# A change to a kernel

A Trainium2 kernel in raw Bass. Each change is traced through the code before it is run; then its result is given, and at the end why.

## The inputs

From the reference program:

~~~python
kernel_name = 'mk_macaron_d1_jaxref_r2_974712'
_drawn_inputs = setup_inputs
def setup_inputs(seed: int=0):
    np.random.seed(seed)
    _w = jnp.asarray
    def _L0_attn_setup():
        import jax, jax.numpy as jnp
        import numpy as np
        B, S, DIM, H = (2, 1024, 512, 16)
        D = DIM // H
        def _xavier(key, shape):
            a = float(np.sqrt(6.0 / (shape[0] + shape[1])))
            return jax.random.uniform(key, shape, minval=-a, maxval=a, dtype=jnp.float32)
        def _split_heads(t):
            b, s, _ = t.shape
            return t.reshape(b, s, H, D).transpose(0, 2, 1, 3).reshape(b * H, s, D)
        key = jax.random.key(seed)
        ks = jax.random.split(key, 8)
        x = jax.random.normal(ks[0], (B, S, DIM), dtype=jnp.float32)
        Wq = _xavier(ks[1], (DIM, DIM))
        Wk = _xavier(ks[2], (DIM, DIM))
        Wv = _xavier(ks[3], (DIM, DIM))
        Wo = _xavier(ks[4], (DIM, DIM))
        bq = jax.random.normal(ks[5], (DIM,), dtype=jnp.float32) * 0.02
        bk = jax.random.normal(ks[6], (DIM,), dtype=jnp.float32) * 0.02
        bv = jax.random.normal(ks[7], (DIM,), dtype=jnp.float32) * 0.02
        bo = jnp.zeros((DIM,), dtype=jnp.float32)
        return {'x': x, 'Wq': Wq, 'bq': bq, 'Wk': Wk, 'bk': bk, 'Wv': Wv, 'bv': bv, 'Wo': Wo, 'bo': bo}
    _L0_attn_in = _L0_attn_setup()
    def _L0_ffn_setup():
        import jax, jax.numpy as jnp
        import numpy as np
        B, S, D, E, H, K = (64, 1024, 512, 32, 2048, 8)
        key = jax.random.key(seed)
        k0, k1, k2, k3 = jax.random.split(key, 4)
        x = jax.random.normal(k0, (B, S, D), jnp.float32)
        gate_w = jax.random.normal(k1, (E, D), jnp.float32) * (1.0 / np.sqrt(D))
        gate_b = jnp.zeros((E,), jnp.float32)
        w1 = jax.random.normal(k2, (E, D + 1, H), jnp.float32) * (1.0 / np.sqrt(D + 1))
        w2 = jax.random.normal(k3, (E, H + 1, D), jnp.float32) * (1.0 / np.sqrt(H + 1))
        return {'x': x, 'gate_w': gate_w, 'gate_b': gate_b, 'w1': w1, 'w2': w2}
    _L0_ffn_in = _L0_ffn_setup()
    _d = {'L0_attn_x': _L0_attn_in['x'], 'L0_attn_Wq': _L0_attn_in['Wq'], 'L0_attn_bq': _L0_attn_in['bq'], 'L0_attn_Wk': _L0_attn_in['Wk'], 'L0_attn_bk': _L0_attn_in['bk'], 'L0_attn_Wv': _L0_attn_in['Wv'], 'L0_attn_bv': _L0_attn_in['bv'], 'L0_attn_Wo': _L0_attn_in['Wo'], 'L0_attn_bo': _L0_attn_in['bo'], 'L0_ffn_gate_w': _L0_ffn_in['gate_w'], 'L0_ffn_gate_b': _L0_ffn_in['gate_b'], 'L0_ffn_w1': _L0_ffn_in['w1'], 'L0_ffn_w2': _L0_ffn_in['w2']}
    _x0 = _d['L0_attn_x']
    _d['L0_attn_x'] = jax.random.normal(jax.random.fold_in(jax.random.key(seed), 1), (8, 1024, 512), dtype=_x0.dtype)
    del _x0
    return _d
def setup_inputs(seed=0):
    import zlib
    import numpy as np
    out = dict(_drawn_inputs(seed))
    spreads = {'L0_attn_bo': (0.0, 0.1), 'L0_ffn_gate_b': (0.0, 2.0)}
    factors = {'L0_attn_bq': 64.0, 'L0_attn_bk': 64.0, 'L0_attn_bv': 2.881}
    for name, (base, spread) in spreads.items():
        noise = np.random.default_rng([zlib.crc32(name.encode()), seed]).standard_normal(out[name].shape)
        drawn = base * np.exp(spread * noise) if base else spread * noise
        out[name] = jnp.asarray(drawn.astype(out[name].dtype))
    for name, factor in factors.items():
        out[name] = (out[name] * factor).astype(out[name].dtype)
    return out
~~~

## The kernel

This version passes the check below. Parts that the changes do not touch are left out, as marked.

~~~python
import concourse.bass as bass
from concourse import mybir
from contextlib import ExitStack
class Engine:
    def __init__(self, eng):
        self.eng, self.met = eng, {}
    def wait_ge(self, sem, value):
        if value > self.met.get(id(sem), 0):
            self.eng.wait_ge(sem, value)
            self.met[id(sem)] = value
    def dma_start(self, out, in_):
        return self.eng.dma_start(out, in_)
def macaron_block(nc, x, Wq, bq, Wk, bk, Wv, bv, Wo, bo, gate_w, gate_b, w1, w2, out):
# ... lines 14 to 18 left out
    B, S, D, E, H = 8, 1024, 512, 32, 2048
    NT = B * S // 128
# ... lines 21 to 23 left out
    pd = nc.dram_tensor("p_scratch", (NT, 128, 3, D), F).ap()
    x2d = nc.dram_tensor("x2_scratch", (B, S, D), F).ap()
# ... lines 26 to 29 left out
    with ctx:
# ... lines 31 to 35 left out
        ps = ctx.enter_context(nc.psum_tensor("ps", [128, 8, 512], F))
# ... lines 37 to 57 left out
        IDN, TRI = a.take(128), a.take(128)
        tri_at = a.at
        a.take(256)
        GT = a.take(128).rearrange("p (k e) -> p k e", k=4)
        BK, BO = a.take(512), a.take(512)
        SM = a.take(384)
# ... lines 64 to 91 left out
        KH, KL, ATH, ATL = (halves(f"s{i}", wo_at + 512 * i, 512) for i in range(4))
# ... lines 93 to 103 left out
        X2, AT = s.take(512), s.take(512)
        PB += [s.take(1536).rearrange("p (u n) -> p u n", u=3) for _ in range(2)]
        QT, KT = s.take(512), s.take(512)
        ST = s.take(2048).rearrange("p (r n) -> p r n", r=4)
        XT3A = [s.take(512).rearrange("p (k t) -> p k t", k=4) for _ in range(2)]
        L = [at(xs_at, 1024), s.take(1024)]
        assert s.at == 4 * SLOT
        n3 = Area(hid_at)
        NX = 13
        XN3 = [n3.take(512) for _ in range(NX)]
        KV = [n3.take(128) for _ in range(2)]
        XT3 = [n3.take(512).rearrange("p (k t) -> p k t", k=4) for _ in range(2)]
        XT3 += XT3A
# ... lines 117 to 125 left out
        TILES = [[XLA[n // 4][:, n % 4, :] for n in range(4 * NX4)], XN3]
# ... lines 127 to 132 left out
        RS = [SM[:, 52 + i:53 + i] for i in range(4)]
        NHALF = SM[:, 56:57]
        GB = SM[:, 57:58]
# ... lines 136 to 144 left out
        VEG, RSG, NMG = ([SM[:, p + 4 * i:p + 4 + 4 * i] for i in range(2)] for p in (128, 136, 144))
        STD = SM[:, 160:224]
        BVT = SM[:, 224:228]
        SX2 = [SM[:, 228 + i:229 + i] for i in range(2)]
        SQ2 = [SM[:, 230 + i:231 + i] for i in range(2)]
# ... lines 150 to 167 left out
        s_max, s_rep, s_nmx, s_ne, s_exp, s_rsum, s_wt, s_mtr, s_mt, s_mtok, s_pr3, s_mend, s_mg = (
            sem(n) for n in ("s_max", "s_rep", "s_nmx", "s_ne", "s_exp", "s_rsum", "s_wt", "s_mtr", "s_mt", "s_mtok",
                             "s_pr3", "s_mend", "s_mg"))
# ... lines 171 to 178 left out
        s_eb, s_qb, s_qe, s_ke, s_v, s_ktT, s_kt, s_qtT, s_qt, s_S, s_st, s_av, s_at = (sem(n) for n in (
            "s_eb", "s_qb", "s_qe", "s_ke", "s_v", "s_ktT", "s_kt", "s_qtT", "s_qt", "s_S", "s_st", "s_av", "s_at"))
        s_kh, s_kl, s_after, s_ath, s_atl, s_woh, s_wol = (sem(n) for n in (
            "s_kh", "s_kl", "s_after", "s_ath", "s_atl", "s_woh", "s_wol"))
        s_upto, s_pr, s_red, s_rcp, s_qn, s_kv, s_kva, s_nm = (sem(n) for n in (
            "s_upto", "s_pr", "s_red", "s_rcp", "s_qn", "s_kv", "s_kva", "s_nm"))
        s_op, s_x2, s_x2sq, s_x2ve, s_x2rs, s_x2n, s_g3T, s_xt3, s_lg3, s_L3, s_fin, s_fout = (
            sem(n) for n in ("s_op", "s_x2", "s_x2sq", "s_x2ve", "s_x2rs", "s_x2n", "s_g3T", "s_xt3", "s_lg3",
                             "s_L3", "s_fin", "s_fout"))
# ... lines 188 to 190 left out
        before = {}
# ... lines 192 to 201 left out
        def logged(m):
            return m // 4 * 4
        def quad(b):
            return slice(32 * (b % 4), 32 * (b % 4) + 32)
        def h4(t):
            return t.rearrange("p (g n) -> p g n", g=4)
# ... lines 208 to 212 left out
        def mm(o, l, r, start, stop):
            return nc.tensor.matmul(o, l, r, start=start, stop=stop, skip_group_check=True)
# ... lines 215 to 218 left out
        def tt(o, p, q, op):
            return nc.vector.tensor_tensor(o, p, q, op)
        def consts_pool(pool):
            n = 0
            for o, v in ((IDN, 0.0), (TRI, 1.0), (HALF, 0.5), (NHALF, -0.5), (MG[:, :, 256:280], 0.0)):
# ... lines 224 to 232 left out
            select(TRI, [[1, 128]], -1, 0, ALU.is_ge, 0.0)
# ... lines 234 to 242 left out
        def hidden_pool(pool, p):
# ... lines 244 to 247 left out
            else:
                pool.wait_ge(s_mtok, 16)
# ... lines 250 to 256 left out
        def consts_act(act):
            act.wait_ge(s_cst, 7)
            nc.scalar.copy(UPTO, TRI).then_inc(s_tri, 1)
            nc.scalar.activation(AFTER, TRI, ACT.Identity, scale=-1.0, bias=1.0).then_inc(s_tri, 1)
        def topk_max(dve, e):
            R_ = quad(e % 8)
            if e < 8:
                dve.wait_ge(s_L4, 2 * e + 2)
            else:
                dve.wait_ge(s_L3, 8 * (e - 8) + 8)
            nc.vector.max(T8[R_, :], L[e // 8][R_, :]).then_inc(s_max, 1)
        def topk_replace(dve, e):
            R_, b, m = quad(e % 8), e % 8, e // 8
            dve.wait_ge(s_max, e + 1)
            nc.vector.match_replace(M[m][R_, b // 4, :], T8[R_, :], L[e // 8][R_, :], LOWEST).then_inc(s_rep, 1)
            nc.vector.tensor_scalar(NMX[R_, :], T8[R_, 0:1], -1.0, None, ALU.mult).then_inc(s_nmx, 1)
        def topk_mask(dve, e):
            R_, b, m = quad(e % 8), e % 8, e // 8
            W = M[m][R_, b // 4, :]
            dve.wait_ge(s_rep, e + 1)
            tt(W, L[e // 8][R_, :], W, ALU.not_equal).then_inc(s_ne, 1)
        def topk_exp(act, e):
            R_ = quad(e % 8)
            act.wait_ge(s_nmx, e + 1)
            act.wait_ge(s_ne, e + 1)
            nc.scalar.activation(L[e // 8][R_, :], L[e // 8][R_, :], ACT.Exp, bias=NMX[R_, :], accum_out=SUM[R_, :]).then_inc(s_exp, 1)
        def topk_weights(dve, e):
            R_, b, m = quad(e % 8), e % 8, e // 8
            W = M[m][R_, b // 4, :]
            dve.wait_ge(s_exp, e + 1)
            nc.vector.reciprocal(RSUM[R_, :], SUM[R_, :]).then_inc(s_rsum, 1)
            dve.wait_ge(s_rsum, e + 1)
            nc.vector.scalar_tensor_tensor(out=W, in0=L[e // 8][R_, :], scalar=RSUM[R_, :], in1=W, op0=ALU.mult,
                                           op1=ALU.mult).then_inc(s_wt, 1)
        def merge_transpose_pe(pe, e, k):
            b, m = e % 8, e // 8
            q = 32 * (b % 4)
            pe.wait_ge(s_wt, e + 1)
            for c in range(8):
                t = nc.tensor.transpose(ps[:, k, 32 * c:32 * c + 32],
                                        M[m][q:q + 32, b // 4, 128 * c:128 * c + 128], IDN[q:q + 32, q:q + 32])
            t.then_inc(s_mtr, 1)
        def merge_transpose_act(act, e, k):
            act.wait_ge(s_mtr, e + 1)
            act.wait_ge(s_mtok, e)
            nc.scalar.copy(MT, ps[:, k, 0:256].rearrange("p (c e) -> p c e", c=8)).then_inc(s_mt, 1)
        def merge_tokens_pe(pe, e, k):
            b, m = e % 8, e // 8
            pe.wait_ge(s_mt, e + 1)
            for h in range(2):
                for c in range(4):
                    t = mm(ps[32 * c:32 * c + 32, k, :], MT[:, 4 * h + c, :],
                           TILES[m][(8 * b + 4 * h + c) % len(TILES[m])], h == 0, h == 1)
            t.then_inc(s_mtok, 1)
        def merge_tokens_act(act, e, k):
            act.wait_ge(s_mtok, e + 1)
            act.wait_ge(s_mend, e)
            nc.scalar.copy(PR3[e // 8], ps[:, k, :]).then_inc(s_pr3, 1)
        def merge_end_pe(pe, e, k):
            pe.wait_ge(s_pr3, e + 1)
            for j in range(4):
                t = nc.tensor.transpose(ps[:, k, 128 * j:128 * j + 128],
                                        PR3[e // 8].rearrange("p (c k) -> p k c", k=4)[:, j, :], IDN[:, :])
            t.then_inc(s_mend, 1)
        def merge_end_dve(dve, e, k):
            dve.wait_ge(s_mend, e + 1)
            if e >= 8:
                dve.wait_ge(s_used, 4 * E - 2)
            nc.vector.tensor_reduce(
                MG[:, :, 0:256].rearrange("p k (e b) -> p k e b", b=8)[:, :, :, e % 8],
                ps[:, k, :].rearrange("p (k q e) -> p k e q", k=4, q=4), AX.X, ALU.add).then_inc(s_mg, 1)
        def gate_sp(sp):
# ... lines 329 to 337 left out
            for g in range(NG + 1):
# ... lines 339 to 342 left out
                for b in batch(g, 5):
                    for n in (2 * b + NX4, 2 * b + 1 + NX4):
                        if n < NG:
                            sp.wait_ge(s_mtok, b + 1)
# ... lines 347 to 349 left out
        def gate_pe(pe):
# ... lines 351 to 356 left out
            for g in range(-2, NG + 5):
                for b in batch(g, 6):
                    pe.wait_ge(s_mg, b)
                    merge_end_pe(pe, b, 7)
# ... lines 361 to 370 left out
                if 0 <= g - 1 < NG:
# ... lines 372 to 376 left out
                    for j in range(4):
                        t = mm(ps[q:q + 32, 4, :], GT[:, j, :], XT4[h % 3][:, j, :], j == 0, j == 3)
                    t.then_inc(s_lg4, 1)
                for b in batch(g, 4):
                    pe.wait_ge(s_mt, b)
                    merge_transpose_pe(pe, b, 5)
                for b in batch(g, 5):
                    pe.wait_ge(s_pr3, b)
                    merge_tokens_pe(pe, b, 6)
        def gate_act(act):
            act.wait_ge(s_gwT, 1)
            nc.scalar.copy(GT, ps[:, 0, 0:128].rearrange("p (k e) -> p k e", k=4)).then_inc(s_gt, 1)
            for g in range(-2, NG + 5):
                for j in range(4):
                    n = 4 * g + j
                    if 0 <= g < NG and not xt4_on_dve(n):
# ... lines 393 to 395 left out
                        nc.scalar.copy(XT4[g % 3][:, :, 128 * j:128 * j + 128],
                                       ps[:, n % 4, :].rearrange("p (k t) -> p k t", k=4)).then_inc(s_xt4a, 1)
                    if 0 <= g + 1 < NG:
                        h = g + 1
                        act.wait_ge(s_nm4, h + 1)
                        nc.scalar.activation(XLA[h % NX4][:, j, :], XLA[h % NX4][:, j, :], ACT.Identity,
                                             bias=NMG[h % 2][:, j:j + 1],
                                             scale=RSG[h % 2][:, j:j + 1]).then_inc(s_norm, 1)
                if 0 <= g - 1 < NG:
# ... lines 405 to 410 left out
                    nc.scalar.activation(L[0][q:q + 32, 512 * i:512 * i + 512], ps[q:q + 32, 4, :], ACT.Identity,
                                         bias=GB[q:q + 32, :]).then_inc(s_L4, 1)
                for b in batch(g, 4):
                    merge_transpose_act(act, b, 5)
                for b in batch(g, 5):
                    merge_tokens_act(act, b, 6)
                for b in batch(g, 3):
                    topk_exp(act, b)
        def gate_dve(dve):
            for g in range(-2, NG + 5):
                if 0 <= g + 1 < NG:
# ... lines 422 to 424 left out
                    nc.vector.scalar_tensor_tensor(out=NMG[h % 2], in0=MVG[h % 2][:, :, 0], scalar=-1.0,
                                                   in1=RSG[h % 2], op0=ALU.mult, op1=ALU.mult).then_inc(s_nm4, 1)
# ... lines 427 to 437 left out
                for b in batch(g, 4):
                    topk_weights(dve, b)
                for b in batch(g, 6):
                    merge_end_dve(dve, b, 7)
# ... lines 442 to 449 left out
                for b in batch(g, 3):
                    topk_max(dve, b)
                    topk_replace(dve, b)
                    topk_mask(dve, b)
        def gate_pool(pool):
            pool.wait_ge(s_cst, 7)
            for g in range(NG):
# ... lines 457 to 460 left out
                nc.gpsimd.tensor_tensor(STD[:, 4 * g:4 * g + 4], VEG[g % 2], HALF.broadcast_to([128, 4]),
                                        ALU.pow).then_inc(s_std, 1)
                pool.wait_ge(s_std, g + 1)
                nc.gpsimd.tensor_tensor(RSG[g % 2], VEG[g % 2], NHALF.broadcast_to([128, 4]), ALU.pow).then_inc(s_rs4, 1)
# ... lines 465 to 489 left out
        def load_weight(sp, m):
            if m < 2:
                sp.wait_ge(s_mg, 8)
# ... lines 493 to 496 left out
        def load_xg(sp, h):
            sp.wait_ge(s_mtok, 4)
# ... lines 499 to 525 left out
        def experts_pe(pe, p):
            pe.wait_ge(d_b1, 64 * p + 64)
            pe.wait_ge(s_mg, 8 * p + 8)
            for e in range(E):
                x, g = E * p + e, 4 * (E * p + e)
                pe.wait_ge(s_hg, x)
                for j in range(4):
                    r = 32 * j + e
                    mm(ps[32 * j:32 * j + 32, 0, :], IDN[:, r:r + 1].broadcast_to([128, 32]), B1, True, False)
                for kt in range(4):
# ... lines 536 to 538 left out
                    for j in range(4):
                        t = mm(ps[32 * j:32 * j + 32, 0, :], MG[:, kt, 8 * e:8 * e + 32],
# ... lines 541 to 559 left out
                for j in range(4):
# ... lines 561 to 563 left out
                    for q in range(4):
                        t = mm(ps[32 * q:32 * q + 32, k, :], HT[e % 4][:, 128 * q + 32 * j:128 * q + 32 * j + 32],
# ... lines 566 to 575 left out
        def scatter_pe(pe, p, G):
            pe.wait_ge(s_selc, 17)
            pe.wait_ge(s_pt, 8 * p + G + 1)
            for half in range(2):
                off = 128 * half + 28 - 4 * G
                t = mm(ps[:, 6 + half, :], SEL[:, off:off + 128], PT[G % 2], G == 0, G == 7)
            t.then_inc(s_sel, 1)
        def experts_act(act, p):
            for e in range(E):
# ... lines 585 to 595 left out
                if e % 4 == 3:
                    act.wait_ge(s_used, 4 * x + 4)
                    act.wait_ge(s_sel, 8 * p + G - 1)
                    nc.scalar.copy(PT[G % 2], ps[:, 4 + G % 2, :]).then_inc(s_pt, 1)
# ... lines 600 to 603 left out
        def experts_dve(dve, p):
# ... lines 605 to 623 left out
            for h in range(2):
                tt(O[:, h, :], ps[:, 6 + h, :], B2, ALU.add).then_inc(s_o, 1)
        def weights_pe(pe):
# ... lines 627 to 638 left out
            for g in range(4):
                t = mm(ps[:, 2, :], BVT[:, g:g + 1].broadcast_to([128, 128]), WO[:, g, :], g == 0, g == 3)
            t.then_inc(s_bo, 1)
        def weights_act(act):
            act.wait_ge(d_xts[0], 16 * 6)
            for u in range(16):
                m, kt = u // 4, u % 4
                act.wait_ge(s_wT, u + 1)
                nc.scalar.copy(WTH[m][:, kt, :] if m < 3 else WO[:, kt, :], ps[:, 2 + u % 2, :]).then_inc(s_wth, 1)
        def weights_dve(dve):
            for u in range(12):
                m, kt = u // 4, u % 4
                dve.wait_ge(s_wth, u + 1)
                tt(WTL[m][:, kt, :], ps[:, 2 + u % 2, :], WTH[m][:, kt, :].bitcast(F), ALU.subtract).then_inc(s_wtl, 1)
            dve.wait_ge(s_bo, 1)
            tt(BO, ps[:, 2, :], BO, ALU.add).then_inc(s_bo2, 1)
        def split_act(act, t):
# ... lines 656 to 658 left out
            nc.scalar.copy(XTH[t % 2], XG[h % 2][:, :, 128 * (t % 4):128 * (t % 4) + 128]).then_inc(s_xsh, 1)
        def split_dve(dve, t):
# ... lines 661 to 663 left out
            tt(XTL[t % 2], XG[h % 2][:, :, 128 * (t % 4):128 * (t % 4) + 128], XTH[t % 2].bitcast(F),
               ALU.subtract).then_inc(s_xsl, 1)
        def ahead_pe(pe, t):
# ... lines 667 to 669 left out
            for u in range(3):
# ... lines 671 to 677 left out
                for j in range(4):
                    mm(ps[:, 2 + q % 2, :], XTH[t % 2][:, j, :], WTH[u][:, j, :], j == 0, False)
                    mm(ps[:, 2 + q % 2, :], XTH[t % 2][:, j, :], WTL[u][:, j, :], False, False)
                    t_ = mm(ps[:, 2 + q % 2, :], XTL[t % 2][:, j, :], WTH[u][:, j, :], False, j == 3)
# ... lines 682 to 686 left out
        def ahead_act(act, t):
# ... lines 688 to 692 left out
            for u in range(2):
                q = 3 * t + u
                act.wait_ge(s_pu, q + 1)
                nc.scalar.activation(PST[t % 2][:, u, :], ps[:, 2 + q % 2, :], ACT.Identity,
                                     scale=STD[:, t:t + 1]).then_inc(s_pea, 1)
        def ahead_dve(dve, t):
# ... lines 699 to 703 left out
            nc.vector.tensor_scalar(PST[t % 2][:, 2, :], ps[:, 2 + q % 2, :], STD[:, t:t + 1], None,
                                    ALU.mult).then_inc(s_ped, 1)
        def center_dve(dve):
# ... lines 707 to 712 left out
            for h in range(2):
                dve.wait_ge(s_oag, h + 1)
                nc.vector.tensor_scalar(OC[h], O[:, h, :], MV[h][:, 0:1], 0.5, ALU.subtract, ALU.mult).then_inc(s_oc, 1)
            ahead_dve(dve, NT - 1)
            for h in range(2):
                dve.wait_ge(s_och, h + 1)
                tt(OCL[h], ps[:, 4 + h, :].rearrange("p (k t) -> p k t", k=4), OCH[h].bitcast(F),
# ... lines 720 to 725 left out
        def center_act(act):
            for h in range(2):
                act.wait_ge(s_ocT, h + 1)
                nc.scalar.copy(OCH[h], ps[:, 4 + h, :].rearrange("p (k t) -> p k t", k=4)).then_inc(s_och, 1)
        def outer_pe(pe, v):
# ... lines 731 to 733 left out
            for k in range(4):
                mm(ps[:, v % 2, :], OCH[h][:, k, :], WTH[u][:, k, :], k == 0, False)
                mm(ps[:, v % 2, :], OCH[h][:, k, :], WTL[u][:, k, :], False, False)
                t = mm(ps[:, v % 2, :], OCL[h][:, k, :], WTH[u][:, k, :], False, k == 3)
            t.then_inc(s_ow, 1)
        def outer_act(act, v):
            act.wait_ge(s_ow, v + 1)
            nc.scalar.copy(OW[v], ps[:, v % 2, :]).then_inc(s_os, 1)
# ... lines 742 to 747 left out
            for u in range(3):
                sp.wait_ge(s_os, 3 * h + u + 1)
                for b in range(4 * h, 4 * h + 4):
                    sp.dma_start(OS[b][32 * u:32 * u + 32, :], OW[3 * h + u][quad(b), :]).then_inc(d_os[h], 16)
        def attention_sp(sp):
            def load_x1(n):
                sp.dma_start(X1[n % 4], xs[n]).then_inc(d_x1[n % 4], 16)
            def load_p(n):
                sp.wait_ge(d_pst[n % 2], 16 * (n // 2 + 1))
                sp.dma_start(PB[n % 4], pd[n]).then_inc(d_pb[n % 4], 16)
            def load_m(b):
                for u in range(4):
                    sp.dma_start(MS[b % 2][32 * u:32 * u + 32, :], M[0][quad(b), b // 4, :]).then_inc(d_ms[b % 2], 16)
            sp.wait_ge(s_used, 4 * E - 3)
            load_m(0)
            load_x1(0)
            load_m(1)
            for n in range(1, 4):
                load_x1(n)
            sp.wait_ge(s_used, 4 * E - 2)
            load_p(0)
            load_p(1)
            sp.wait_ge(s_used, 4 * E - 1)
            load_p(2)
            load_p(3)
            for h in range(2):
                outer_sp(sp, h)
            for n in range(-2, NT + 2):
                if 4 <= n + 3 < NT:
                    sp.wait_ge(s_x2, n)
                    load_x1(n + 3)
                if 0 <= n - 1 < NT:
                    sp.wait_ge(s_x2, n)
                    sp.dma_start(x2s[n - 1], X2).then_inc(d_x2[(n - 1) % 2], 16)
                if 0 <= n and n + 4 < NT:
                    sp.wait_ge(s_av, n + 1)
                    load_p(n + 4)
                m = n + 2
                if 0 <= m < NT and m % 8 == 7 and m // 8 + 2 < B:
                    sp.wait_ge(s_c, m + 1)
                    load_m(m // 8 + 2)
                if n == 1:
                    sp.wait_ge(s_ow, 6)
                    for g in range(4 * E, 4 * E + 3):
                        load_chunk(sp, g)
                if n == NT:
                    sp.wait_ge(s_pr, NT)
                    load_b1(sp)
                    sp.wait_ge(s_av, NT)
                    sp.wait_ge(d_x2[0], 16 * 16)
                    sp.wait_ge(d_x2[1], 16 * 16)
                    load_fx(sp, 0)
                    load_fx(sp, 4)
                if n == NT + 1:
                    sp.wait_ge(s_op, NT)
                    load_chunk(sp, 4 * E + 3)
                    sp.wait_ge(s_x2n, NT)
                    sp.wait_ge(d_x2[1], 16 * (NT // 2))
                    for i in (1, 2, 3, 5, 6):
                        load_fx(sp, i)
            sp.wait_ge(s_mg, 16)
            load_b2(sp)
            load_fx(sp, 7)
            sp.wait_ge(d_x2[0], 16 * (NT // 2))
            sp.wait_ge(d_x2[1], 16 * (NT // 2))
        def attention_pe(pe):
            center_pe(pe)
            for v in range(5):
                outer_pe(pe, v)
            pe.wait_ge(s_tri, 2)
            pe.wait_ge(s_wol, 1)
            for n in range(-2, NT + 9):
                live = 0 <= n < NT
                nxt = 0 <= n + 1 < NT
                c, i = n % 8, n % 4
                gb, done = divmod(n - 10, 8)
                if live and c < 7:
                    pe.wait_ge(s_pr, n + 1)
                    mm(ps[:, 2, :], AFTER, KH, False, False)
                    mm(ps[:, 2, :], AFTER, KL, False, False).then_inc(s_after, 1)
# ... lines 828 to 845 stand in the diff
                            t = mm(ps[32 * r:32 * r + 32, 3, 32 * g:32 * g + 32], PB[i][:, 1, at_:at_ + 32],
                                   PB[i][:, 2, at_:at_ + 32], True, True)
                    t.then_inc(s_kv, 1)
                if live:
                    pe.wait_ge(s_kt, n + 1)
                    pe.wait_ge(s_qt, n + 1)
                    for s_ in (s_x1sq, s_tk, s_tq, s_tv):
                        pe.wait_ge(s_, min(n + 2, NT))
                    for g in range(4):
                        for r in range(4):
                            R_ = slice(32 * r, 32 * r + 32)
                            t = mm(ps[:, 4 + r, 128 * g:128 * g + 128], h4(KT)[R_, g, :], h4(QT)[R_, g, :], True, True)
                            if g == 3:
                                t.then_inc(s_S, 1)
# ... lines 860 to 865 stand in the diff
                    pe.wait_ge(s_atl, n)
                    for g in range(4):
                        t = mm(ps[:, 0, :], h4(ATL)[:, g, :], WOH[:, g, :], False, g == 3)
                    t.then_inc(s_op, 1)
                if nxt:
                    pe.wait_ge(s_pr, n + 1)
                    pe.wait_ge(s_kh, n + 2)
                    mm(ps[:, 2, :], UPTO, KH, (n + 1) % 8 == 0, False)
                    pe.wait_ge(s_kl, n + 2)
                    mm(ps[:, 2, :], UPTO, KL, False, False).then_inc(s_upto, 1)
                if 0 <= n - 2 < NT:
# ... lines 877 to 883 stand in the diff
                    if live:
                        pe.wait_ge(s_st, 4 * n + 4)
                    for s_ in (s_x1sq, s_tk, s_tq, s_tv):
                        pe.wait_ge(s_, n + 2)
                    b = m // 8
                    pe.wait_ge(d_ms[b % 2], 64 * (b // 2 + 1))
                    pe.wait_ge(d_os[b // 4], 16 * 16)
                    for u in range(4):
# ... lines 892 to 904 stand in the diff
                        for g in range(4):
                            for r in range(4):
                                R_ = slice(32 * r, 32 * r + 32)
                                mm(ps[R_, 3, 128 * g:128 * g + 128], KV[c % 2][R_, 32 * g:32 * g + 32],
                                   h4(QT)[R_, g, :], g == 0, False)
                    for g in range(4):
                        for r in range(4):
                            o = ps[32 * r:32 * r + 32, 3, 128 * g:128 * g + 128]
                            t = mm(o, PB[i][:, 2, 128 * g + 32 * r:128 * g + 32 * r + 32],
                                   h4(ST[:, r, :])[:, g, :], c == 0, True)
# ... lines 915 to 935 stand in the diff
            nc.scalar.copy(WOH, WO).then_inc(s_woh, 1)
            for v in range(6):
                outer_act(act, v)
            act.wait_ge(s_bk, 1)
            nc.scalar.activation(BK, BK, ACT.Exp).then_inc(s_eb, 1)
            for n in range(-2, NT + 9):
                live = 0 <= n < NT
                nxt = 0 <= n + 1 < NT
                m = n + 1
                gb, done = divmod(n - 10, 8)
                if nxt:
                    act.wait_ge(s_x1, m + 1)
                    nc.scalar.activation(ps[:, 7, :], X1[m % 4], ACT.Square, bias=SX1[m % 2], scale=-float(D),
                                         accum_out=SQ1[m % 2]).then_inc(s_x1sq, 1)
                if live:
                    act.wait_ge(s_ktT, n + 1)
                    act.wait_ge(s_S, 4 * n)
                    nc.scalar.copy(KT, ps[:, 0, :]).then_inc(s_kt, 1)
                    act.wait_ge(s_qtT, n + 1)
                    act.wait_ge(s_av, n)
                    nc.scalar.copy(QT, ps[:, 1, :]).then_inc(s_qt, 1)
                if nxt:
                    act.wait_ge(s_tk, m + 1)
                    act.wait_ge(s_x1rs, m + 1)
                    nc.scalar.activation(PB[m % 4][:, 1, :], PB[m % 4][:, 1, :], ACT.Exp,
                                         scale=RS[m % 2]).then_inc(s_ke, 1)
                    act.wait_ge(s_ke, m + 1)
                    act.wait_ge(s_wol, 1)
                    act.wait_ge(s_upto, m)
                    act.wait_ge(s_after, kvs(m))
                    nc.scalar.copy(KH, PB[m % 4][:, 1, :]).then_inc(s_kh, 1)
                    act.wait_ge(s_tq, m + 1)
                    nc.scalar.activation(PB[m % 4][:, 0, :], PB[m % 4][:, 0, :], ACT.Exp,
                                         scale=RS[m % 2]).then_inc(s_qe, 1)
                    act.wait_ge(s_tv, m + 1)
                    nc.scalar.activation(PB[m % 4][:, 2, :], PB[m % 4][:, 2, :], ACT.Identity,
                                         scale=RS[m % 2]).then_inc(s_v, 1)
# ... lines 973 to 1000 stand in the diff
                    act.wait_ge(s_lg3, m // 4 + 1)
# ... lines 1002 to 1013 stand in the diff
            tt(WOL, WO, WOH.bitcast(F), ALU.subtract).then_inc(s_wol, 1)
            for n in range(-2, NT + 9):
                live = 0 <= n < NT
                nxt = 0 <= n + 1 < NT
                c = n % 8
                gb, done = divmod(n - 10, 8)
                m = n + 1
                if nxt:
                    dve.wait_ge(s_c, m + 1)
                    dve.wait_ge(d_x1[m % 4], 16 * (m // 4 + 1))
                    nc.vector.scalar_tensor_tensor(out=X1[m % 4], in0=ps[:, 7, :], scalar=0.5, in1=X1[m % 4],
                                                   op0=ALU.mult, op1=ALU.add,
                                                   accum_out=SX1[m % 2]).then_inc(s_x1, 1)
# ... lines 1027 to 1032 stand in the diff
                    if c:
                        dve.wait_ge(s_kva, kvs(n))
# ... lines 1035 to 1046 stand in the diff
                    dve.wait_ge(s_x1b, m + 1)
                    if m:
                        dve.wait_ge(s_x2n, m)
                        dve.wait_ge(d_x2[(m - 1) % 2], 16 * ((m - 1) // 2 + 1))
                    nc.vector.scalar_tensor_tensor(out=X2, in0=ps[:, 0, :], scalar=1.0, in1=X1[m % 4], op0=ALU.mult,
                                                   op1=ALU.add, accum_out=SX2[m % 2]).then_inc(s_x2, 1)
                if nxt:
                    j = (n + 1) % 4
                    dve.wait_ge(s_upto, n + 2)
                    dve.wait_ge(s_qb, n + 2)
                    tt(PR, ps[:, 2, :], PB[j][:, 0, :], ALU.mult).then_inc(s_pr, 1)
                    dve.wait_ge(s_pr, n + 2)
                    nc.vector.tensor_reduce(DEN, PR.rearrange("p (h d) -> p h d", h=16), AX.X, ALU.add).then_inc(s_red, 1)
                    dve.wait_ge(s_red, n + 2)
# ... lines 1061 to 1073 stand in the diff
            for n in range(-2, NT + 2):
                m = n + 1
                if 0 <= m < NT:
                    j = m % 4
                    Q3 = PB[j][:, 0, :].rearrange("p (h d) -> p h d", h=16)
                    pool.wait_ge(s_x1sq, m + 1)
                    pool.wait_ge(s_atl, n)
                    nc.gpsimd.tensor_scalar(VE[m % 2], SQ1[m % 2], 1.0 / D ** 3, EPS, ALU.mult,
                                            ALU.add).then_inc(s_x1ve, 1)
                    pool.wait_ge(s_x1ve, m + 1)
                    for s_ in (s_ke, s_qe, s_v):
                        pool.wait_ge(s_, m - 1)
                    nc.gpsimd.tensor_tensor(RS[m % 2], VE[m % 2], NHALF, ALU.pow).then_inc(s_x1rs, 1)
                    pool.wait_ge(s_kh, m + 1)
                    pool.wait_ge(s_x1rs, m + 1)
                    nc.gpsimd.tensor_tensor(KL, PB[j][:, 1, :], KH.bitcast(F), ALU.subtract).then_inc(s_kl, 1)
                    pool.wait_ge(s_qe, m + 1)
                    pool.wait_ge(s_kl, m + 1)
                    nc.gpsimd.tensor_tensor(PB[j][:, 0, :], PB[j][:, 0, :], BK, ALU.mult).then_inc(s_qb, 1)
                    pool.wait_ge(s_qb, m + 1)
                    nc.gpsimd.tensor_tensor(X1[j], X1[j], BO, ALU.add).then_inc(s_x1b, 1)
                    pool.wait_ge(s_rcp, m + 1)
                    pool.wait_ge(s_x1b, m + 1)
                    nc.gpsimd.tensor_tensor(Q3, Q3, RDEN.unsqueeze(2).broadcast_to([128, 16, 32]),
                                            ALU.mult).then_inc(s_qn, 1)
                m = n - 1
                if 0 <= m < NT:
                    pool.wait_ge(s_x2sq, m + 1)
                    pool.wait_ge(s_x2n, m - 1)
                    pool.wait_ge(s_qn, min(n + 2, NT))
                    nc.gpsimd.tensor_scalar(VE[2 + m % 2], SQ2[m % 2], 1.0 / D ** 3, EPS, ALU.mult,
                                            ALU.add).then_inc(s_x2ve, 1)
                    pool.wait_ge(s_x2ve, m + 1)
                    nc.gpsimd.tensor_tensor(RS[2 + m % 2], VE[2 + m % 2], NHALF, ALU.pow).then_inc(s_x2rs, 1)
                    pool.wait_ge(s_x2rs, m + 1)
                    nc.gpsimd.tensor_scalar(NM[m % 2], SX2[m % 2], RS[2 + m % 2], -1.0 / D, ALU.mult,
                                            ALU.mult).then_inc(s_nm, 1)
                if 0 <= n < NT:
                    pool.wait_ge(s_ath, n + 1)
                    pool.wait_ge(s_nm, n)
                    nc.gpsimd.tensor_tensor(ATL, AT, ATH.bitcast(F), ALU.subtract).then_inc(s_atl, 1)
        def final_sp(sp):
            for i in range(NT // 4):
                h, c = i // 8, i % 8
                dst = outs[32 * h:32 * h + 32].rearrange("(r c) p d -> c p r d", r=4)[c]
                sp.wait_ge(s_fout, 4 * i + 4)
                sp.dma_start(dst, FX[i]).then_inc(d_fs, 16)
            sp.wait_ge(d_fs, 16 * (NT // 4))
        def final_pe(pe):
            pe.wait_ge(s_o, 4)
            for i in range(NT // 4):
                h, c = i // 8, i % 8
                pe.wait_ge(s_fout, 4 * i - 4)
                for r in range(4):
                    R_ = slice(32 * r, 32 * r + 32)
                    t = mm(ps[:, 4 * (i % 2) + r, :], M[1][R_, h, 128 * c:128 * c + 128], O[R_, h, :], True, True)
                t.then_inc(s_fin, 1)
        def final_dve(dve):
            for i in range(NT // 4):
                dve.wait_ge(s_fin, i + 1)
                dve.wait_ge(d_fl[(i >= 8) + (i >= 14)], 16 * (2 if i >= 14 else 6 if i >= 8 else 8))
                for r in range(4):
                    nc.vector.scalar_tensor_tensor(out=FX[i][:, r, :], in0=ps[:, 4 * (i % 2) + r, :], scalar=0.5,
                                                   in1=FX[i][:, r, :], op0=ALU.mult, op1=ALU.add).then_inc(s_fout, 1)
        block = ctx.enter_context(nc.Block())
        @block.sync
        def _(eng):
            sp = Engine(eng)
            gate_sp(sp)
            experts_sp(sp, 0)
            attention_sp(sp)
            experts_sp(sp, 1)
            final_sp(sp)
        @block.gpsimd
        def _(eng):
            pool = Engine(eng)
            consts_pool(pool)
            gate_pool(pool)
            keybias_pool(pool)
            hidden_pool(pool, 0)
# ... lines 1154 to 1197 left out
~~~

## The check

Each version is built for the chip and then run in the instruction-level simulator with its race detector on. The run must end, and the outputs must be finite and agree with the reference within bounds. A version can fail by a data race, a semaphore race, a deadlock, NaN or inf, wrong values, a read of memory that it has not written, or a refusal by the build. The simulator fills memory that was never written with NaN and refuses most reads of bytes that still belong to an earlier tile. The race detector takes semaphore waits and drains, with what follows from them, as order. Queue order serves between TensorE's matmuls and transposes, except in the row-tile case below; on another engine it does not order a compute instruction's write after an earlier compute instruction's read, whatever the distance. It also counts as data races, when nothing orders them, two engines on one PSUM bank and 32-partition quadrant, reads included; two matmuls from different row tiles of one tiling mode into one bank and quadrant; and two Pool instructions in which different Q7 cores both read or both write the same 16 partitions, the cores being counted from each operand's start partition. A wait on an engine's compute instruction covers its earlier compute instructions. Most reads of SBUF or PSUM bytes last written under another tensor's name are refused, padding included.

## Change 1, to the kernel above

~~~diff
--- before.py
+++ after.py
@@ -828,18 +828,18 @@
                 if live:
                     pe.wait_ge(s_ke, n + 1)
                     pe.wait_ge(s_x2, n - 1)
+                    pe.wait_ge(s_L3, logged(n - 2))
+                    if n > 8:
+                        pe.wait_ge(s_mt, 8 + (n - 5) // 8)
+                        pe.wait_ge(s_pr3, 8 + (n - 7) // 8)
+                        pe.wait_ge(s_mg, 8 + (n - 8) // 8)
                     transpose4(0, PB[i][:, 1, :]).then_inc(s_ktT, 1)
                     pe.wait_ge(s_qn, n + 1)
                     pe.wait_ge(s_xt3, n - 2)
-                    pe.wait_ge(s_L3, logged(n - 2))
                     transpose4(1, PB[i][:, 0, :]).then_inc(s_qtT, 1)
                 if live and c < 7:
                     pe.wait_ge(s_v, n + 1)
                     pe.wait_ge(s_at, n)
-                    if n > 10:
-                        pe.wait_ge(s_mt, 8 + (n - 5) // 8)
-                        pe.wait_ge(s_pr3, 8 + (n - 6) // 8)
-                        pe.wait_ge(s_mg, 8 + (n - 7) // 8)
                     for g in range(4):
                         for r in range(4):
                             at_ = 128 * g + 32 * r
@@ -860,6 +860,8 @@
                 if 0 <= n - 1 < NT:
                     pe.wait_ge(s_ath, n)
                     pe.wait_ge(s_x2, n - 1)
+                    if n == NT:
+                        pe.wait_ge(s_mg, 15)
                     for g in range(4):
                         mm(ps[:, 0, :], h4(ATH)[:, g, :], WOH[:, g, :], g == 0, False)
                         mm(ps[:, 0, :], h4(ATH)[:, g, :], WOL[:, g, :], False, False)
@@ -877,7 +879,6 @@
                     pe.wait_ge(s_x2n, n - 1)
                     pe.wait_ge(s_qt, min(n + 1, NT))
                     pe.wait_ge(s_xt3, n - 2)
-                    pe.wait_ge(s_L3, logged(n - 2))
                     transpose4(1, XN3[(n - 2) % NX]).then_inc(s_g3T, 1)
                 m = n + 2
                 if m < NT:
@@ -892,13 +893,25 @@
                         t = mm(ps[:, 4 + u, :], MS[b % 2][32 * u:32 * u + 32, 128 * (m % 8):128 * (m % 8) + 128],
                                OS[b][32 * u:32 * u + 32, :], True, True)
                     t.then_inc(s_c, 1)
+                if 0 <= n - 2 < NT and (n - 2) % 4 == 3:
+                    pe.wait_ge(s_x2, min(n, NT))
+                    pe.wait_ge(s_xt3, n - 1)
+                    for k in range(4):
+                        for j in range(4):
+                            t = mm(ps[32 * j:32 * j + 32, 0, 0:128], GT[:, k, :], XT3[j][:, k, :], k == 0, k == 3)
+                    t.then_inc(s_lg3, 1)
+                if n >= 10 and done in (2, 4, 5):
+                    pe.wait_ge(s_x2, min(n, NT))
+                    pe.wait_ge(s_L3, logged(min(n, NT + 2) - 2))
+                if n >= 10 and done == 2:
+                    merge_transpose_pe(pe, 8 + gb, 0)
+                if n >= 10 and done == 4:
+                    merge_tokens_pe(pe, 8 + gb, 0)
+                if n >= 10 and done == 5:
+                    merge_end_pe(pe, 8 + gb, 0)
                 if live:
                     pe.wait_ge(s_v, n + 1)
                     pe.wait_ge(s_at, n)
-                    if n > 10:
-                        pe.wait_ge(s_mt, 8 + (n - 5) // 8)
-                        pe.wait_ge(s_pr3, 8 + (n - 6) // 8)
-                        pe.wait_ge(s_mg, 8 + (n - 7) // 8)
                     pe.wait_ge(s_kva, kvs(n + 1))
                     pe.wait_ge(s_st, 4 * n + 4)
                     if c:
@@ -915,21 +928,6 @@
                     t.then_inc(s_av, 1)
                 if n == -2:
                     outer_pe(pe, 5)
-                if 0 <= n - 2 < NT and (n - 2) % 4 == 3:
-                    pe.wait_ge(s_xt3, n - 1)
-                    for k in range(4):
-                        for j in range(4):
-                            t = mm(ps[32 * j:32 * j + 32, 1, 0:128], GT[:, k, :], XT3[j][:, k, :], k == 0, k == 3)
-                    t.then_inc(s_lg3, 1)
-                if n >= 10 and done == 2:
-                    pe.wait_ge(s_at, min(n + 1, NT))
-                    merge_transpose_pe(pe, 8 + gb, 3)
-                if n >= 10 and done == 3:
-                    pe.wait_ge(s_at, min(n + 1, NT))
-                    merge_tokens_pe(pe, 8 + gb, 3)
-                if n >= 10 and done == 4:
-                    pe.wait_ge(s_at, min(n + 1, NT))
-                    merge_end_pe(pe, 8 + gb, 3)
         def attention_act(act):
             center_act(act)
             act.wait_ge(s_xsl, NT)
@@ -973,28 +971,22 @@
                 if 0 <= n - 2 < NT:
                     t = n - 2
                     act.wait_ge(s_nm, t + 1)
+                    if t >= NX:
+                        act.wait_ge(s_mtok, 8 + (t - NX) // 8 + 1)
                     nc.scalar.activation(XN3[t % NX], X2, ACT.Identity, bias=NM[t % 2],
                                          scale=RS[2 + t % 2]).then_inc(s_x2n, 1)
-                if n >= 10 and done == 1:
-                    topk_exp(act, 8 + gb)
-                if 0 <= n - 1 < NT:
-                    t = n - 1
-                    act.wait_ge(s_x2, t + 1)
-                    if t >= NX:
-                        act.wait_ge(s_mtok, 8 + (t - NX) // 8 + 1)
-                    nc.scalar.activation(XN3[t % NX], X2, ACT.Square, bias=SX2[t % 2], scale=-float(D),
-                                         accum_out=SQ2[t % 2]).then_inc(s_x2sq, 1)
                 if 0 <= n - 2 < NT:
                     act.wait_ge(s_g3T, n - 1)
                     act.wait_ge(s_lg3, (n - 2) // 4)
                     nc.scalar.copy(XT3[(n - 2) % 4], ps[:, 1, :].rearrange("p (k t) -> p k t", k=4)).then_inc(s_xt3, 1)
-                if live:
-                    act.wait_ge(s_av, n + 1)
-                    act.wait_ge(s_atl, n)
-                    nc.scalar.copy(AT, ps[:, 3, :]).then_inc(s_at, 1)
-                    act.wait_ge(s_at, n + 1)
-                    act.wait_ge(s_op, n)
-                    nc.scalar.copy(ATH, AT).then_inc(s_ath, 1)
+                if 0 <= n - 1 < NT:
+                    t = n - 1
+                    act.wait_ge(s_x2, t + 1)
+                    act.wait_ge(s_atl, t)
+                    nc.scalar.activation(AT, X2, ACT.Square, bias=SX2[t % 2], scale=-float(D),
+                                         accum_out=SQ2[t % 2]).then_inc(s_x2sq, 1)
+                if n >= 10 and done == 1:
+                    topk_exp(act, 8 + gb)
                 if 0 <= n - 2 < NT and (n - 2) % 4 == 3:
                     m = n - 2
                     q = 32 * (m // 8 % 4)
@@ -1002,12 +994,20 @@
                     act.wait_ge(s_wt, 8 + m // 8 - 3)
                     for j in range(4):
                         at_ = 128 * ((m - 3 + j) % 8)
-                        nc.scalar.activation(L[1][q:q + 32, at_:at_ + 128], ps[32 * j:32 * j + 32, 1, 0:128],
+                        nc.scalar.activation(L[1][q:q + 32, at_:at_ + 128], ps[32 * j:32 * j + 32, 0, 0:128],
                                              ACT.Identity, bias=GB[32 * j:32 * j + 32, :]).then_inc(s_L3, 1)
                 if n >= 10 and done == 2:
-                    merge_transpose_act(act, 8 + gb, 3)
-                if n >= 10 and done == 3:
-                    merge_tokens_act(act, 8 + gb, 3)
+                    merge_transpose_act(act, 8 + gb, 0)
+                if n >= 10 and done == 4:
+                    merge_tokens_act(act, 8 + gb, 0)
+                if live:
+                    act.wait_ge(s_av, n + 1)
+                    act.wait_ge(s_atl, n)
+                    act.wait_ge(s_x2sq, n)
+                    nc.scalar.copy(AT, ps[:, 3, :]).then_inc(s_at, 1)
+                    act.wait_ge(s_at, n + 1)
+                    act.wait_ge(s_op, n)
+                    nc.scalar.copy(ATH, AT).then_inc(s_ath, 1)
         def attention_dve(dve):
             center_dve(dve)
             dve.wait_ge(s_woh, 1)
@@ -1027,6 +1027,18 @@
                     dve.wait_ge(d_pb[m % 4], 16 * (m // 4 + 1))
                     for u, s_ in ((1, s_tk), (0, s_tq), (2, s_tv)):
                         tt(PB[m % 4][:, u, :], ps[:, 4 + u, :], PB[m % 4][:, u, :], ALU.add).then_inc(s_, 1)
+                if n >= 10 and done == 0:
+                    topk_max(dve, 8 + gb)
+                if n >= 10 and done == 1:
+                    topk_mask(dve, 8 + gb)
+                if n >= 10 and done == 2:
+                    topk_weights(dve, 8 + gb)
+                if live:
+                    dve.wait_ge(s_av, n)
+                    for r in range(4):
+                        dve.wait_ge(s_S, 4 * n + r + 1)
+                        tt(h4(ST[:, r, :]), h4(ps[:, 4 + r, :]), TRI.unsqueeze(1).broadcast_to([128, 4, 128]),
+                           ALU.mult).then_inc(s_st, 1)
                 if live and c < 7:
                     dve.wait_ge(s_kv, kvs(n) + 1)
                     dve.wait_ge(s_av, n)
@@ -1035,12 +1047,6 @@
                         tt(KV[(c + 1) % 2], ps[:, 3, 0:128], KV[c % 2], ALU.add).then_inc(s_kva, 1)
                     else:
                         nc.vector.tensor_copy(KV[1], ps[:, 3, 0:128]).then_inc(s_kva, 1)
-                if live:
-                    dve.wait_ge(s_av, n)
-                    for r in range(4):
-                        dve.wait_ge(s_S, 4 * n + r + 1)
-                        tt(h4(ST[:, r, :]), h4(ps[:, 4 + r, :]), TRI.unsqueeze(1).broadcast_to([128, 4, 128]),
-                           ALU.mult).then_inc(s_st, 1)
                 if 0 <= n - 1 < NT:
                     m = n - 1
                     dve.wait_ge(s_op, m + 1)
@@ -1061,13 +1067,9 @@
                     dve.wait_ge(s_qn, n + 1)
                     nc.vector.reciprocal(RDEN, DEN).then_inc(s_rcp, 1)
                 if n >= 10 and done == 0:
-                    topk_max(dve, 8 + gb)
                     topk_replace(dve, 8 + gb)
-                    topk_mask(dve, 8 + gb)
-                if n >= 10 and done == 1:
-                    topk_weights(dve, 8 + gb)
-                if n >= 10 and done == 4:
-                    merge_end_dve(dve, 8 + gb, 3)
+                if n >= 10 and done == 5:
+                    merge_end_dve(dve, 8 + gb, 0)
         def attention_pool(pool):
             pool.wait_ge(s_bo2, 1)
             pool.wait_ge(s_eb, 1)
~~~

### Trace

1. The hunks in order.
- PE K transpose: `s_L3`, `s_mt`, `s_pr3` and `s_mg` waits go before `transpose4(0, ...)` (bank 0). The bank 1 transpose loses its `s_L3` wait and the KV matmuls (bank 3) lose their merge waits.
- PE output projection: `s_mg >= 15` at n == NT (bank 0).
- PE x2 transpose: `s_L3` dropped (bank 1).
- PE: the logits move from bank 1 to bank 0, the merge from bank 3 to bank 0, before the attention matmuls. `merge_tokens` goes to done 4 and `merge_end` to done 5.
- ACT: the x2 Square writes AT instead of XN3. The XT3 copy, topk_exp, logits copy and merge copies come before the AT copy.
- DVE: max at done 0 early, replace at done 0 at the end, mask at done 1, weights at done 2, merge_end at done 5. The ST loop comes before the KV add.

2. Loop constants. NT is 64, and n runs -2..72. For n >= 10, `divmod(n - 10, 8)` gives e = 8 + gb. Batch 8 has its max at n = 10, mask and exp at 11, weights, transpose and MT copy at 12, tokens at 14, end at 15. The last batch, gb = 7, has its max at 66 and its end at 71, inside the range. The value n = 72 - 10 = 62 gives done 6, so nothing is left over.

3. Does L[1] hold its data at the max? The max waits `s_L3 >= 8*(e-8)+8`. Logits are made at n - 2 = 3, 7, ..., so n = 5, 9, 13; each adds 4. At n = 10 the value 8 comes from n = 5 and 9. ACT issues n = 9's copy without needing DVE n = 10. For gb = 7 the value is 64, from n = 65. This closes.

4. Bank 0 over one PE trip, in order: K transpose, projection of n-1, logits, merge, then next trip. For the K transpose: the earlier reader was DVE's X2 add, covered by `s_x2 >= n - 1`. The trip before issued the projection of n-2, whose add gives s_x2 = n-1. Logits of trip n-1 (m = n-3, when (n-3)%4==3) are read by ACT. `logged(n-2) = (n-2)//4*4`: n = 6 gives 4, all copies from trip 5. At n = 10 it is 8. Good.

5. Merge readers before the K transpose at trip n. The transpose is at trip 12 + 8gb, so at n = 13 `8 + (13-5)//8` = 9, met by s_mt of batch 8. At n = 12 it is 8, met by the gate. Tokens at 14: n = 15 gives `8 + 8//8` = 9. End at 15: n = 16 gives `8 + 8//8` = 9. At n = 9, 8 + 0 each, and (9-8)//8 = 0. All exact.

6. Projection after the K transpose in the same trip: ACT's KT copy must have read bank 0. The live part waits `s_kt >= n + 1` before S, earlier than the projection. At n = NT no K transpose is issued, so the previous trip's bank 0 readers matter. Trip 63 has done = 53 % 8 = 5, merge_end of gb = 6, e = 14, and s_mg reaches 15: the new wait covers it. Logits of trip 61 were covered by trip 62's wait `logged(60)` = 60.

7. Logits at trip n wait `s_x2 >= min(n, NT)`, the add of m = n-1, so the projection's reader is finished. At n = 65 min gives 64. At trips with both logits and merge: n % 4 == 1 has done = (n-10)%8 of 3 or 7, never 2, 4 or 5. Trip 65 is done 7.

8. Merge trips wait s_x2 and `logged(min(n,66)-2)`. n = 12: 8. n = 14: m = 12, 12, from trip 13. n = 68: 64. Consecutive merge uses: tokens at 14 after MT copy through `s_mt` in merge_tokens_pe. End after `s_pr3`. Transpose at 20 after end at 15: `s_mg` was waited in trip 16. For the tail, gb = 7: transpose 68, tokens 70, end 71. The end of gb = 6 is at 63, waited at 64. Closed.

9. Row and column tiles. The logits use full K of 128 with column tiles 32*j. `merge_transpose_pe` uses row tile q; its predecessor in bank 0 was read and waited through s_x2 (at n = 68 through s_L3), which follows the TensorE writes. Tokens contract 128 rows, after s_mt. The transpose's 32 output rows lie in quadrant 0 unless the output partition base differs; `ps[:, k, ...]` has 128 rows, since IN is [32,128]. This is the same form as in the gate.

10. Does a cycle arise through bank 0 waits? In trip n PE now waits, before the attention matmuls, on s_x2 = n. DVE order in trip n: x1 and P adds (if nxt), topk, ST, KV add, X2 add of n-1, PR, then replace and merge_end. The P adds wait on `s_c >= n+2`, issued by PE in trip n-1 (its m = n+1). ST needs s_S of trip n, issued earlier by PE. KV needs s_kv. X2 needs s_op from projection n-1, earlier on PE in trip n, and `s_x2n >= n-1` with `d_x2`. s_x2n = n-1 is XN3 of t = n-2, ACT trip n, which is after the PB Exp copies and before its waits on s_av. SP's x2 store n-2 follows s_x2. No need of s_av(n+1).

11. What does ACT need before that? `s_xt3` copy: `s_g3T >= n-1`, PE trip n's x2 transpose, which waits `s_x2n >= n-1`, `s_qt >= n+1`. Fine. Then Square waits `s_x2 >= n`, DVE. Then topk_exp at done 1: `s_nmx` by DVE replace at the end of trip n-1, `s_ne` by DVE mask trip n, early. Logits copy: s_lg3 from PE trip n before av. merge_transpose_act waits s_mtr from PE before av, which waits s_wt, DVE trip n early, needing s_exp from ACT trip n-1. merge_tokens_act waits s_mtok in PE trip n, before av, and `s_mend >= e`. AT copy waits s_av, after all. The order is consistent.

12. The c_m chunk in PE trip n (m = n+2) comes before the merge and waits `s_st >= 4n+4` and s_x1sq, s_tk, s_tq, s_tv >= n+2. DVE's ST in trip n waits `s_av >= n`, given by trip n-1. Topk sits before ST: weights at done 2 waits `s_exp >= e+1`, ACT trip n-1. In ACT trip n-1 topk_exp follows Square, waiting s_x2 = n-1, DVE trip n-1. Mask at done 1 waits `s_rep >= e+1`, from the prior trip's end. All behind.

13. topk hazards on buffers. Replace reads T8 under `s_max`, then writes M[1]. NMX is written without a wait on an earlier exp reader in that quadrant, eight trips times four back; DVE waited s_exp for it. Mask writes W in place after s_rep; exp overwrites L after s_ne and s_nmx. Logits rewrite of L[1] quadrant q: `s_wt >= 8 + m//8 - 3`; m//8 ranges to 7 and q = m//8 % 4, so m = 35 (block 4) needs s_wt = 9. Met.

14. AT as Square's output: who reads AT? ATH copy on ACT, ATL on Pool. Square of t = n-1 waits `s_atl >= t` = n-1, but AT's last written value at ACT trip n is from trip n-1 (index n-1), read by Pool for ATL whose count is n. Pool `s_atl` after index n-1 is n. So `s_atl >= t` with t = n-1 covers only index n-2. Is index n-1's ATL read ordered otherwise?

15. Square first waits `s_x2 >= t + 1` = n. DVE's s_x2 = n follows `s_op >= n`, and PE's projection n-1 waits `s_atl >= n` before its last four matmuls, which carry s_op. So ATL of index n-1 finished before s_x2 = n. The ATH read on ACT of AT: s_op also follows `s_ath >= n`. Closed by `pe.wait_ge(s_atl, n)`.

16. AT then is rewritten by the copy, waiting `s_x2sq >= n`, exactly Square t = n-1's count; at n = 0 it is 0. Good. PR3, MT, KV and X2: does anything read the Square output? Only accum_out matters. At t = 63 (n = 64) Square writes AT, with no later reader.

17. XN3 slots. The XN3 write is now first for slot t % 13, and waits s_mtok for t >= 13: t = 13 needs 9, batch 8's tokens. That write is ACT trip 15; tokens come on PE at trip 14. Good. t = 21 needs 10, tokens at trip 22, ACT trip 23. Batch 8 reads tiles 0..7 and t = 13..20 use slots 0..7; t = 16..20 reuse 3..7. t = 21 takes slot 8. Batch 9 reads tiles 8..15, held in slots 8..12 and 0..2, and t = 21 waits for batch 9. Tokens of batch 9 at trip 22 need tile 15, written at trip 17. The x2 transpose reader of slot t-13 precedes through s_g3T waited on ACT. Closed.

18. X2's readers: XN3 and Square both on ACT. The X2 add waits `s_x2n >= m`, m = n-1: XN3 of index n-2. Square of n-2 happened on ACT trip n-1, before it, and s_x2n covers earlier ACT instructions. SQ2 and SX2 by parity: SQ2[t%2] is rewritten two trips on; Pool read it before s_nm, which the XN3 in between waited. XN3 at trip n needs s_nm = n-1, Pool index n-2 in its trip n-1, needing `s_x2sq >= n-1`, ACT trip n-1. Pool trip n-1 then waits s_ath = n for ATL after it. That is ACT trip n-1's end. No cycle: s_nm precedes.

19. But Pool's s_nm in trip n-1 waits `s_qn >= n+1`, and Pool's m = n block waits s_rcp = n+1 from DVE trip n-1, after X2 add n-2. That X2 add waits s_op, ATH of n-2. Behind.

20. Bank 3 and bank 1. Bank 3 now holds KV products and attention. KV matmuls wait `s_at >= n`, so the AT copy of n-1 is finished; attention waits `s_kva >= kvs(n+1)`. DVE's KV add now follows ST; PE issues S after KV, and ST needs `s_kt`, `s_qt`, no s_kva. PE waits s_kva only at attention. KV[(c+1)%2] write: waits `s_av >= n`, so earlier reads ended. Bank 1: Q transpose waits `s_xt3 >= n-2`, the only other reader; the x2 transpose waits s_qt and s_xt3. XT3 slots: copy waits `s_lg3 >= (n-2)//4`. Good.

21. Banks 4..7: ST reads before the c matmuls, guarded by s_st. ACT's bank 7 Square unaffected. Merge_end on DVE at the trip's end: s_mend from PE trip 15, and PE's next K transpose waits s_mg; DVE trip 15 reaches it after PR, which needs s_upto = n+2 from PE trip n, earlier than the merge. RDEN waits `s_qn >= n+1`, behind. MG writes wait `s_used >= 4E-2`, long met. Closes without a cycle.

22. Replace at DVE's trip end, after max early in the trip; mask next trip. ACT exp at trip 11 waits s_ne, DVE trip 11 before ST; ST needs PE S and `s_av >= n`. At n = 66 and later, no live parts: SP at n == NT+1 waits `s_op`, `s_x2n`, then `s_mg >= 16`, met at trip 71. MS, X1 loads unaffected.

23. Weighing: no unordered access and no cycle was found. The riskiest new access is Square's write into AT while Pool may still read it, its own `s_atl` wait one short; the `pe.wait_ge(s_atl, n)` before the s_op matmuls closes it through s_x2. Remaining doubt lies in left-out lines such as the definitions of `kvs`, `transpose4` and the load areas. The forecast is a pass.

Verdict before the run: it passes the check (chance of passing: 81 in 100).

### Result

The version passed the check. It also gave the right result on a Trainium2 chip.

## Why change 1 passed

A near version failed with a data race:

~~~text
PsumBankConflict: PSUM bank conflict (core 0): PE WRITE(ps) and the earlier DVE READ(ps) both use PSUM bank 0, partitions 0-31, and nothing orders them: the earlier instruction is DVE instruction #1296 and engine PE is only synchronized with DVE instructions through #1295.
Prior Instruction I-9618 : DVE TensorReduce wait:S[s_mend]>=15 out=[dt.float32@big_set+36870:[[38272, 128], [280, 4], [8, 32]]] in=[dt.float32@ps_set:[[4096, 128], [128, 4], [1, 32], [32, 4]]] op=AluOpType.add axis=AxisListType.X  update:S[s_mg]++1
[cut]
~~~

From that version to this one:

~~~diff
--- before.py
+++ after.py
@@ -861,4 +861,6 @@
                     pe.wait_ge(s_ath, n)
                     pe.wait_ge(s_x2, n - 1)
+                    if n == NT:
+                        pe.wait_ge(s_mg, 15)
                     for g in range(4):
                         mm(ps[:, 0, :], h4(ATH)[:, g, :], WOH[:, g, :], g == 0, False)
~~~

Bank 0 now holds four users: the K transpose, the output projection, the logits and the merge. The weak spot is the trip after the last K transpose.

`merge_end_dve` reads bank 0 on DVE. In the middle trips, the next K transpose waits for it: at n = 16 the wait is `8 + (16 - 8) // 8` = 9.

For gb = 6 the merge ends at n = 63, since 10 + 48 + 5 = 63. At n = 64 nothing is live, so that wait is absent and the projection of tile 63 is the next write into bank 0. Its `pe.wait_ge(s_x2, n - 1)` asks for 63, which the X2 add of tile 62 gives. DVE issues that add just before the reduce.

The near version shows the gap: the earlier instruction is a TensorReduce waiting `S[s_mend]>=15`, and PE is synchronized only through DVE #1295, likely that X2 add. The PE write is not named; likely it is the first projection matmul at n = 64. `if n == NT: pe.wait_ge(s_mg, 15)` waits for exactly that reduce.

The deciding rule comes from the check and the PSUM page of the Trainium skill: two engines on one bank and quadrant, reads included, must be ordered.

The trace in hindsight. The forecast was right. Step 6 decided it: it put the merge end of e = 14 at trip 63, found no K transpose at n == NT, and closed the projection with the wait for 15, the line that separates the near version. Step 23 ranked the AT rewrite as riskiest; its closure in step 15 through `pe.wait_ge(s_atl, n)` holds.

Step 9 is false in "The transpose's 32 output rows lie in quadrant 0": each [32, 128] input gives 128 output rows, over all four quadrants. The closing wait does not depend on it. Step 18 leaves a reader of X2 out: SP's store `sp.dma_start(x2s[n - 1], X2)` reads it too, and the `d_x2` wait before the X2 add, named in step 10, orders that one.

Step 20 leaned on `kvs`, whose definition is left out. The clean run settles the doubt over `kvs`, `transpose4` and the load areas for the simulator; a chip run also gave the right result.

To carry over. When work is moved into a PSUM bank whose guard sits inside a conditional block, check the first trip on which that block no longer runs, and see that the next write to the bank still waits for the last reader.
